# A change to a kernel

A Trainium2 kernel in Tile. Each change is traced through the code before it is run; then its result is given, and at the end why.

## The inputs

From the reference program:

~~~python
kernel_name = 'mk_pixart_seq_d1_seqx_r4_8f379d'
~~~

The reference program's inputs, by name, type and shape:

~~~text
x: float32 [8, 512, 256]
cond_1024: float32 [8, 256]
ctx_1024: float32 [8, 64, 256]
L0_xcond_ln_gamma: float32 [256]
L0_xcond_ln_beta: float32 [256]
L0_xcond_Wq: float32 [256, 256]
L0_xcond_Wk: float32 [256, 256]
L0_xcond_Wv: float32 [256, 256]
L0_xcond_router_W: float32 [768, 3]
L0_xcond_router_b: float32 [3]
L0_xcond_e_w1: float32 [3, 768, 512]
L0_xcond_e_b1: float32 [3, 512]
L0_xcond_e_w2: float32 [3, 512, 256]
L0_xcond_e_b2: float32 [3, 256]
L0_xcond_gate_w1: float32 [768, 256]
L0_xcond_gate_b1: float32 [256]
L0_xcond_gate_w2: float32 [256, 256]
L0_xcond_gate_b2: float32 [256]
L0_xcond_out_w: float32 [256, 256]
L0_xcond_out_b: float32 [256]
~~~

## The kernel

This version passes the check below. Parts that the changes do not touch are left out, as marked.

~~~python
from contextlib import ExitStack
import concourse.bass as bass
import concourse.tile as tile
from concourse import mybir
from concourse.masks import make_identity
from concourse._compat import with_exitstack
F32 = mybir.dt.float32
AF = mybir.ActivationFunctionType
ALU = mybir.AluOpType
AX = mybir.AxisListType
PSUM = bass.MemoryType.PSUM
@with_exitstack
# ... lines 13 to 36 left out
):
    nc = tc.nc
    P = 128
    B, T, H = x.shape
    CT = context.shape[1]
    E, C3, RH = e_w1.shape
    KH = H // P
    NT = T // P
    RC = RH // P
# ... lines 46 to 49 left out
    ED = E - 1
    NP = B // 2
    LN_EPS = 1e-5
    SCALE = float(H) ** -0.5
    const = ctx.enter_context(tc.tile_pool(name="const", bufs=1))
    dram = ctx.enter_context(tc.tile_pool(name="dram", bufs=2, space=bass.MemoryType.DRAM))
    setup = ctx.enter_context(tc.tile_pool(name="setup", bufs=2))
    xpool = ctx.enter_context(tc.tile_pool(name="xpool", bufs=2))
    npool = ctx.enter_context(tc.tile_pool(name="npool", bufs=2))
    work = ctx.enter_context(tc.tile_pool(name="work", bufs=2))
# ... lines 60 to 63 left out
    def bank(i, name):
        ps = psum.tile([P, 512], F32, tag=f"b{i}", name=name)
        bank_of[ps.name] = i
        return ps
# ... lines 68 to 79 left out
    def gpsimd_behind(column):
        nc.gpsimd.tensor_copy(behind_t, column)
# ... lines 82 to 84 left out
    TB = 32
    NH = T // 2
    NJ = NH // TB
    SIDES = [(i, h) for i in range(2) for h in range(2)]
# ... lines 89 to 94 left out
    def load_x(b):
# ... lines 96 to 141 left out
    for src, n in (
        (e_b1.rearrange("e (c p) -> (e c) p", p=P), NE),
        (gate_b1.rearrange("(c p) -> c p", p=P), KH),
        (ln_gamma.rearrange("(c p) -> c p", p=P), KH),
        (ln_beta.rearrange("(c p) -> c p", p=P), KH),
        (gate_b2.rearrange("(c p) -> c p", p=P), KH),
# ... lines 148 to 168 left out
    S1, S2, S4 = range(3)
    def load_first(g, part):
        src, n = (e_w1[g], RH) if g < E else (gate_w1, H)
# ... lines 172 to 177 left out
    def load_anchor(g):
        src = e_w1[g] if g < E else gate_w1
        nc.sync.dma_start(wa[g], rows_of(src[anchor, :]))
    def combine(a, sums, add):
        (a11, a12), (a21, a22) = a
        s1, s2, s4 = sums
        add(s1, a21, a22, ALU.add)
        add(s2, s1, a11, ALU.subtract)
        add(a21, a11, a21, ALU.subtract)
        add(s4, a12, s2, ALU.subtract)
# ... lines 188 to 209 left out
    QB = 32
# ... lines 211 to 229 left out
        for _ in range(n):
# ... lines 231 to 272 left out
        ps = bank(1, "ps_kq").rearrange("p (m n) -> p m n", n=H)
# ... lines 274 to 282 left out
        ps = bank(1 - m, f"ps_m_{m}")
# ... lines 284 to 289 left out
    def keep_keys(m):
        first = m0[:, m * B : (m + 1) * B]
# ... lines 292 to 298 left out
    def router_anchor():
        ps = bank(1, "ps_rb")
# ... lines 301 to 304 left out
        for k in range(KH):
            nc.tensor.matmul(
                ps[:ED, :B], rw2[:, k, :ED], beta_c[:, k : k + 1].to_broadcast([P, B]),
                start=False, stop=(k == KH - 1),
            )
        dst = rrow.rearrange("e (i j) -> e j i", i=2)
        src = ps[:ED, :B].rearrange("e (j i) -> e j i", i=2)
        nc.scalar.activation(dst, src, AF.Identity, bias=rb_c[:, 0:1])
    def store_router_anchor():
        nc.gpsimd.dma_start(rbd.rearrange("i j e -> e (i j)"), rrow)
    def load_router_column():
        nc.gpsimd.dma_start(
            rw_all.rearrange("p d e -> p (d e)"),
            router_W[:H, :].rearrange("d e -> (d e)").partition_broadcast(P),
        )
        nc.gpsimd.dma_start(gamma_all, ln_gamma.partition_broadcast(P))
    def router_column():
        nc.gpsimd.tensor_tensor(gg, rw_all[:, :, ED], rw_all[:, :, 0], ALU.subtract)
        nc.gpsimd.tensor_tensor(gg, gg, gamma_all, ALU.mult)
    def spread_router_bias():
        for i in range(2):
            nc.gpsimd.dma_start(
                rbias[row_half(i), :, :].rearrange("p j e -> p (j e)"),
                rbd[i].rearrange("j e -> (j e)").partition_broadcast(CT),
            )
    def store_router_rows(j):
        S["vrd", j] = dram.tile([2, ED, CT], F32, tag="vrd", name=f"vrd_{j}")
        for i in range(2):
            nc.gpsimd.dma_start(
                S["vrd", j][i].rearrange("e c -> c e"), S["vw", j][row_half(i), R0:]
            )
    def spread_router_rows(j):
        vrd = S.pop(("vrd", j))
        S["vr", j] = work.tile([P, ED, 2, TB], F32, tag="vr", name=f"vr_{j}", bufs=1)
        for i in range(2):
            nc.gpsimd.dma_start(
                S["vr", j][row_half(i), :, :, :].rearrange("p e g c -> p (e g c)"),
                vrd[i].rearrange("e c -> (e c)").partition_broadcast(CT),
            )
    abias = const.tile([P, NCH, B], F32, tag="abias", name="abias")
    ar = {}
    def turned(ps, rows_of_k, weights, first):
        for k in range(KH):
            w = weights[:, k, :].rearrange("p (c i f) -> p i c f", i=P // QB, f=QB)
            for i in range(P // QB):
                dst = ps[i * QB : (i + 1) * QB, first : first + weights.shape[2] // (P // QB)]
                nc.tensor.matmul(
                    dst.rearrange("p (c f) -> p c f", f=QB), rows_of_k[:, k, :], w[:, i, :, :],
                    start=(k == 0), stop=(k == KH - 1),
                )
    def anchor_rows(g):
        ps = bank(3, "ps_ar_e")[:, : KH * QB]
        turned(ps, condT, wa[g], 0)
        ar[g] = setup.tile([P, KH * QB], F32, tag="ar", name="ar_e", bufs=1)
        nc.vector.transpose(ar[g], ps)
    def late_anchors():
        ps = bank(7, "ps_ar")
# ... lines 362 to 364 left out
        blocks = work.tile([P, KH, T], F32, tag="xg", name="ar_blocks", bufs=1)[:, 0, :]
        n = E * P + KH * QB
        nc.vector.transpose(blocks[:, :n], ps[:, :n])
        for g in range(E):
            ar[g] = blocks[:, g * P : (g + 1) * P]
        ar["b2"] = blocks[:, E * P : n]
    def anchor_columns(g):
        n = RC if g < E else KH
        cs = slice(g * RC, g * RC + n)
        nc.vector.tensor_tensor(
            abias[:, cs, :],
            ar[g].rearrange("p (c b) -> p c b", b=QB)[:, :, :B],
            b1_c[:, cs].unsqueeze(2).to_broadcast([P, n, B]),
            ALU.add,
# ... lines 379 to 384 stand in the diff
    ow_sb = const.tile([P, KH, H], F32, tag="ow_sb", name="ow_sb")
    gw2_sb = const.tile([P, KH, H], F32, tag="gw2_sb", name="gw2_sb")
    gw2s = const.tile([P, 3, P], F32, tag="gw2s", name="gw2s")
    w2 = {}
    def load_blocks(dst, src, halved=0):
        for k, plane in enumerate(dst):
            for i in range(P // TB):
                lo = k * P + i * TB
                n = NH if k * (P // TB) + i < halved else T
                for t in range(0, T, n):
                    nc.sync.dma_start(
                        plane[i * TB : (i + 1) * TB, t : t + n].rearrange("r (j c) -> r j c", c=TB),
                        src[t : t + n, lo : lo + TB].rearrange("(j r) c -> r j c", r=TB),
                    )
    def late_scratch():
        scr = scratch(1, 1, "scr_wa")
        wa[1], wa[2] = by_k(scr[:, :HK], RH), by_k(scr[:, HK:], RH)
    def load_second(e):
        if e + 1 < E:
# ... lines 404 to 412 stand in the diff
        if u == 0:
            w2["T"] = [
                work.tile([P, T], F32, tag="r22", name="w2T_0", bufs=1),
                work.tile([P, 2, NJ, TB], F32, tag="w", name="w2T_1", bufs=1).rearrange(
                    "p g j c -> p (g j c)"
                ),
            ]
        for k in range(KH):
            nc.vector.transpose(
                w2["T"][u % 2][:, k * H : (k + 1) * H], w2[e][k][:, i * P : (i + 2) * P]
            )
    def second_layer(u):
        e, i = u // 2, 2 * (u % 2)
        ps = bank((4, 6, 7, 3)[u % 4], f"ps_w2o_{u}")
        for d in range(2):
            for k in range(KH):
                c = k * H + d * P
                nc.tensor.matmul(
                    ps[:, d * H : (d + 1) * H], w2["T"][u % 2][:, c : c + P], ow_sb[:, k, :],
                    start=(k == 0), stop=(k == KH - 1),
                )
        c = e * RC + i
# ... lines 435 to 440 stand in the diff
            [[a[:, :, k, i, :] for k in range(2)] for i in range(2)],
            [w2s[:, s, e * RC // 2 : (e + 1) * RC // 2, :] for s in (S1, S2, S4)],
            nc.gpsimd.tensor_tensor,
        )
    def second_bias():
        nc.vector.tensor_copy(b2o, ar["b2"].rearrange("p (i e) -> p i e", e=QB)[:, :, :E])
        for i in range(KH):
            nc.vector.tensor_scalar(
                b2o[:, i, 1:], b2o[:, i, 1:], b2o[:, i, 0:1], None, ALU.subtract
            )
        nc.vector.tensor_tensor(b2o[:, :, 0], b2o[:, :, 0], ob_c, ALU.add)
    S = {}
    def statistics(b, t0, t1):
        j, i = b // 2, b % 2
        if b % 2 == 0 and t0 == 0:
            S["mv", j] = work.tile([P, 2, NT, nc.vector.BN_AGGR_DIM], F32, tag="mv", name=f"mv_{j}")
            S["sd", j] = work.tile([P, 2, NT], F32, tag="sd", name=f"sd_{j}")
        for t in range(t0, t1):
            st = work.tile([P, nc.vector.BN_STATS_DIM], F32, tag="st", name=f"st_{b}_{t}")
            nc.vector.bn_stats(st, x_sb[b][:, t, :])
            nc.vector.bn_aggr(S["mv", j][:, i, t, :], st)
    def deviation(j, i):
        nc.scalar.activation(S["sd", j][:, i, :], S["mv", j][:, i, :, 1], AF.Sqrt, bias=eps_t)
    def normalize(b, t0=0, t1=NT):
        mv, sd = (S[n, b // 2][:, b % 2] for n in ("mv", "sd"))
        if t0 == 0:
            S["rstd", b] = work.tile([P, NT], F32, tag="rstd", name=f"rstd_{b}")
# ... lines 468 to 470 left out
        for t in range(t0, t1):
            nc.vector.tensor_scalar(
                xn[:, t, :], x_sb[b][:, t, :], mv[:, t, 0:1], rstd[:, t : t + 1], ALU.subtract, ALU.mult
            )
        S["xn", b] = xn
    def scale_x(dst, k, src, vector):
        if vector:
            nc.vector.tensor_scalar(
                dst, src, gamma_c[:, k : k + 1], beta_c[:, k : k + 1], ALU.mult, ALU.add
            )
        else:
            nc.scalar.activation(
                dst, src, AF.Identity, bias=beta_c[:, k : k + 1], scale=gamma_c[:, k : k + 1]
            )
    def transpose_x(b):
        S["nxT", b] = npool.tile([P, KH, T], F32, tag="nxT", name=f"nxT_{b}")
        for k in range(KH):
            pt = misc(f"pt_x_{b}_{k}")
            for t in range(NT):
# ... lines 490 to 493 left out
    def logits(j):
        if ("lg", j) not in S:
            S["lg", j] = work.tile([P, E, NJ], F32, tag="lg", name=f"lg_{j}")
            nc.gpsimd.memset(S["lg", j][:, 0, :], 0.0)
        return S["lg", j]
    def router_part(b, t0=0, t1=NT):
        j, a = b // 2, b % 2
        lg = logits(j)
        junk = work.tile([P, H], F32, tag="pv", name=f"junk_{b}", bufs=1)
        sums = lg[:, 2, a * NT : (a + 1) * NT]
        if j == 0:
            if t0 == 0:
                S["ls", b] = work.tile([P, NT], F32, tag="ls", name=f"ls_{b}")
            sums = S["ls", b]
        for t in range(t0, t1):
            nc.vector.scalar_tensor_tensor(
                junk, S["xn", b][:, t, :], 1.0, gg, ALU.mult, ALU.mult, accum_out=sums[:, t : t + 1]
            )
        if j == 0 and t1 == NT:
# ... lines 513 to 523 left out
    def regroup_x(b):
        xg = work.tile([P, KH, T], F32, tag="xg", name=f"xg_{b}", bufs=1)
        load_blocks([xg[:, k, :] for k in range(KH)], S["xd", b // 2][b % 2])
        S["xg", b] = xg
    def transpose_blocks(b):
        xg = S.pop(("xg", b))
# ... lines 530 to 534 left out
    def combine_x(j, engine, ts=range(4)):
        b11, b21, b12, b22 = (S["nxT", 2 * j + i][:, k, :] for i in range(2) for k in range(KH))
        if 0 in ts:
            S["T", j] = work.tile([P, 3, T], F32, tag="T", name=f"T_{j}", bufs=1)
        t1, t2, t4 = (S["T", j][:, i, :] for i in range(3))
        t3 = b12
        for i, (dst, p, q) in enumerate(((t1, b12, b11), (t2, b22, t1), (t3, b22, b12), (t4, b21, t2))):
# ... lines 542 to 544 left out
        ps = misc(f"ps_s_{j}")
# ... lines 546 to 556 left out
    def exponents(j):
        ps = S.pop(("ps_s", j))
# ... lines 559 to 568 left out
        if j == 0:
            nc.vector.tensor_tensor(w, w, by_token(mx), ALU.subtract)
            nc.scalar.activation(w, w, AF.Exp, scale=SCALE)
            return
        nmx = work.tile([P, NJ], F32, tag="nmx", name=f"nmx_{j}")
        nc.vector.tensor_scalar_mul(nmx, mx, -SCALE)
        for t in range(NJ):
            nc.scalar.activation(
                w[:, :, t, :], w[:, :, t, :], AF.Exp, bias=nmx[:, t : t + 1], scale=SCALE,
# ... lines 578 to 583 left out
    def by_token(a):
        return a.unsqueeze(1).unsqueeze(3).to_broadcast([P, 2, NJ, TB])
    def softmax(j):
        w, sm = S["w", j], S.pop(("sm", j))
        rs = work.tile([P, NJ], F32, tag="rs", name=f"rs_{j}")
        nc.vector.reciprocal(rs, sm)
        nc.vector.tensor_tensor(w, w, by_token(rs), ALU.mult)
    def turn_weights(j):
        wT, w = work.tile([P, T], F32, tag="wT", name=f"wT_{j}", bufs=1), S["w", j]
        S["wT", j] = wT
        nc.vector.transpose(wT, w.rearrange("p g j c -> p (g j c)"))
        for i, h in SIDES:
            nc.vector.transpose(
                wT[side(i, 1 - h), h * NH : (h + 1) * NH],
                w[side(i, h), 1 - h, :, :].rearrange("p j c -> p (j c)"),
            )
    def evidence_logits(j):
        w, vr = S["w", j], S["vr", j]
        S["le", j] = le = work.tile([P, ED, NJ], F32, tag="le", name=f"le_{j}")
        for e in range(ED):
            pv = work.tile([P, 2, NJ, TB], F32, tag="pv", name=f"pv_{j}_{e}", bufs=1)
            nc.vector.tensor_tensor(
                pv, w, vr[:, e, :, :].unsqueeze(2).to_broadcast([P, 2, NJ, TB]), ALU.mult
# ... lines 607 to 610 left out
    def router_logits(j):
        lg, le = S["lg", j], S.pop(("le", j))
        nc.vector.tensor_tensor(
            lg[:, 1:, :], lg[:, 1:, :], rbias[:, j, :].unsqueeze(2).to_broadcast([P, ED, NJ]), ALU.add
        )
        nc.vector.tensor_tensor(lg[:, 1:, :], le, lg[:, 1:, :], ALU.add)
        mx = work.tile([P, NJ], F32, tag="rmx", name=f"rmx_{j}")
        nc.vector.tensor_reduce(mx, lg.rearrange("p e j -> p j e"), AX.X, ALU.max)
        nc.vector.tensor_tensor(
            lg, lg, mx.unsqueeze(1).to_broadcast([P, E, NJ]), ALU.subtract
        )
    def router_exp(j):
        S["ex", j] = work.tile([P, E, NJ], F32, tag="ex", name=f"ex_{j}")
        nc.scalar.activation(S["ex", j], S.pop(("lg", j)), AF.Exp)
    pr = const.tile([P, TB], F32, tag="pr", name="pr")
    nc.gpsimd.memset(pr, 0.0)
    def router(j):
        ex = S.pop(("ex", j))
        sm = work.tile([P, NJ], F32, tag="rsm", name=f"rsm_{j}")
        nc.vector.tensor_reduce(sm, ex.rearrange("p e j -> p j e"), AX.X, ALU.add)
        rs = work.tile([P, NJ], F32, tag="rrs", name=f"rrs_{j}")
        nc.vector.reciprocal(rs, sm)
        nc.vector.tensor_tensor(
            pr[:, : E * NJ].rearrange("p (e j) -> p e j", j=NJ),
            ex, rs.unsqueeze(1).to_broadcast([P, E, NJ]), ALU.mult,
        )
    def spread_probabilities(j):
        n = E * NJ
        prT = work.tile([P, TB], F32, tag="prT", name=f"prT_{j}", bufs=1)
        nc.vector.transpose(prT, pr)
        pd = dram.tile([len(SIDES), E * NH], F32, tag="pd", name=f"pd_{j}")
        for q, (i, h) in enumerate(SIDES):
# ... lines 643 to 654 stand in the diff
        if ("vw", j) not in S and j > JS:
            S["vw", j] = w1[:, KH, :]
        elif ("vw", j) not in S:
            S["vw", j] = work.tile([P, R0 + ED], F32, tag="vw", name=f"vw_{j}", bufs=1)
        n0, n1 = (g * RH, (g + 1) * RH) if g < E else (G0, R0 + ED)
        vw = S["vw", j][:, n0:n1]
        ps = misc(f"ps_vw_{j}_{g}")[:, : n1 - n0]
        for k in range(KH):
            nc.tensor.matmul(
                ps,
                vT[:, k, j * 2 * CT : (j + 1) * 2 * CT],
                w1[:, KH + k, n0:n1],
                start=(k == 0),
                stop=(k == KH - 1),
            )
        copy(vw, ps)
        if whole and g < E:
            value_differences(j, g)
    def value_differences(j, g):
        odd = (w1[:, KH, :] if j > JS else S["vw", j])[CT:, g * RH : (g + 1) * RH]
        odd = odd.rearrange("p (q i c) -> p q i c", i=2, c=P)
        nc.vector.tensor_tensor(odd[:, :, 0, :], odd[:, :, 0, :], odd[:, :, 1, :], ALU.subtract)
    JS = NP - 2
    late_v = {}
    def block_rows(n):
        ctx_of = [slice((JS + i) * 2 * CT, (JS + i + 1) * 2 * CT) for i in range(2)]
        v = [[vT[:, k, ctx_of[i]] for k in range(KH)] for i in range(2)]
        free = [vT[:, k, i * P : (i + 1) * P] for k in range(KH) for i in range(2)]
        if n is None:
            (a11, a12), (a21, a22) = v
            s1, s2, s4, s3 = free
            for dst, p, m, op in (
                (s1, a21, a22, ALU.add), (s2, s1, a11, ALU.subtract),
                (s3, a11, a21, ALU.subtract), (s4, a12, s2, ALU.subtract),
            ):
                nc.vector.tensor_tensor(dst, p, m, op)
# ... lines 691 to 694 left out
    def block_columns(part):
        if part not in late_v:
            if part == 0:
                c0, n = 0, RH
                t4 = const.tile([P, RH], F32, tag="late_t4", name="late_t4")
                ts = ow_sb.rearrange("p k n -> p (k n)"), mr[:, :, : B // 2, :], t4
            else:
                c0, n = 2 * RH, RH // 2
# ... lines 703 to 706 left out
            late_v[part] = w, ts
        return late_v[part]
    def like(a, b):
        return a.rearrange("p (k n) -> p k n", k=KH) if len(b.shape) > 2 else a
    def late_difference(part, n):
        ((b11, b12), (b21, b22)), ts = block_columns(part)
        t1, t2, t4 = (t.rearrange("p k b c -> p k (b c)") if len(t.shape) > 3 else t for t in ts)
        dst, p, m = ((t1, b12, b11), (t2, b22, t1), (b12, b22, b12), (t4, b21, t2))[n]
        wide = next((a for a in (dst, p, m) if len(a.shape) > 2), dst)
        nc.vector.tensor_tensor(like(dst, wide) if len(dst.shape) == 2 else dst,
                                *(like(a, wide) if len(a.shape) == 2 else a for a in (p, m)), ALU.subtract)
    def late_product(part, n, ps, start=False):
        ((b11, b12), (b21, b22)), ts = block_columns(part)
        t1, t2, t4 = (t.rearrange("p k b c -> p k (b c)") if len(t.shape) > 3 else t for t in ts)
        rhs = {1: b11, 2: b21, 3: b22, 4: t4, 5: t1, 6: t2, 7: b12}[n]
        product(like(ps, rhs), block_rows(n), rhs, start)
    def late_homes(part):
        (c0, n) = (0, RH) if part == 0 else (2 * RH, RH // 2)
        first, second = S["vw", JS], w1[:, KH, :]
        return [a[:, c0 + i * n : c0 + (i + 1) * n] for a in (first, second) for i in range(2)]
    def late_values(part, banks):
# ... lines 728 to 731 left out
        def first():
# ... lines 733 to 746 left out
        def fourth():
            late_product(part, 4, u)
            nc.scalar.copy(late_homes(part)[2], u)
            late_product(part, 3, z)
            plus(late_homes(part)[1], z)
            for g in (0, 1) if part == 0 else (2,):
                value_differences(JS, g)
        return first, second, third, fourth
    GROUPS = (NE // 2, *range(NE // 2))
    U, Z, Y = {}, {}, {}
    last_half, finished = {}, {}
    def product(ps, lhsT, rhs, start=False):
        return nc.tensor.matmul(ps, lhsT, rhs, start=start, stop=True, skip_group_check=not start)
    def half_product(ps, lhsT, rhs, half, start, ts):
        prior_half, prior = last_half.get(ps.name, (half, None))
        if prior_half == half or start:
            ins = product(ps[:, ts], lhsT, rhs, start)
        else:
# ... lines 765 to 769 left out
            group = f"half_{tag}_{finished[tag][1]}"
# ... lines 771 to 773 left out
            ins = product(ps[:, ts], lhsT, rhs, start)
# ... lines 775 to 778 left out
    def chunk(n, i, d):
# ... lines 780 to 782 left out
        return S["h", i, c // RC][:, c % RC, :]
    def silu(j, n, i, d, src=None):
        c = 2 * GROUPS[n] + d
        h = chunk(n, i, d)
        nc.scalar.activation(
            h, h if src is None else src, AF.Silu, bias=abias[:, c, 2 * j + i : 2 * j + i + 1]
        )
    def add(n, i, d, part):
        h = chunk(n, i, d)
        nc.vector.tensor_tensor(h, h, part, ALU.add)
    def keep_part(n, i, d, part):
        nc.scalar.copy(chunk(n, i, d), part)
    def hidden(j, q, k, i):
        return S["h", i, 2 * q // RC][:, (2 * q + k) % RC, :]
    def nx_factors(j, n, which):
        return nx_operands(j, n, which)[1:]
    def nx_operands(j, n, which):
        q = GROUPS[n]
        c = 2 * q
        A, Bx, T_ = S["nxT", 2 * j], S["nxT", 2 * j + 1], S["T", j]
        def a(k, d):
            return w1[:, k, (c + d) * P : (c + d + 1) * P]
        dst, lhsT, rhs = {
            1: (U, a(0, 0), A[:, 0, :]),
            2: (Y, a(1, 0), A[:, 1, :]),
            3: (Z, ws[:, S4, q, :], Bx[:, 1, :]),
            4: (U, a(1, 1), T_[:, 2, :]),
            5: (Z, ws[:, S1, q, :], T_[:, 0, :]),
            6: (U, ws[:, S2, q, :], T_[:, 1, :]),
            7: (U, a(0, 1), Bx[:, 0, :]),
        }[which]
        return dst.get(n), lhsT, rhs
    def nx_product(j, n, which, start=False):
        product(*nx_operands(j, n, which), start=start)
    def weigh_chunk(j, m, i, d):
        q = GROUPS[m]
        if d is None:
            b12 = hidden(j, q, 0, 1)
# ... lines 821 to 827 stand in the diff
            for step in steps.get(point, ()):
                step()
        for i in range(2):
            for k in range(KH):
                S["hg", i, k] = hpool.tile([P, T], F32, tag=f"hg{i}{k}", name=f"hg_{2 * j + i}_{k}")
        U[n], Z[n], Y[n] = (bank(i, f"ps_{u}_{j}_{n}") for i, u in ((0, "u"), (2, "z"), (3, "y")))
        nx_product(j, n, 1, True)
        keep_part(n, 0, 0, U[n])
        run(1)
        nx_product(j, n, 5, True)
        keep_part(n, 1, 1, Z[n])
        run(5)
        nx_product(j, n, 2, True)
        nx_product(j, n, 6)
        keep_part(n, 1, 0, U[n])
        run(6)
        nx_product(j, n, 3)
        run(3)
        nx_product(j, n, 7)
        run("sums")
        add(n, 1, 1, U[n])
        run(7)
    SLOTS = (
        "Y.0 W.0 | vw",
        "P2.2 P5.2 | r a00.0",
# ... lines 853 to 857 left out
        "P2.3 P5.1 | st1.0 s10.0 st1.1 s01.0",
        "Y.2 P1.2 | st1.2",
        "P2.1 V.2 | st1.3 k00.2 g0 dev",
        "P6.1 P2.2 | g1",
        "P1.3 P3.2 | a00.2",
        "P6.2 P6.1 | g2 g3",
        "P3.2 P1.3 | k10.1 nm0.0",
        "Y.1 P5.3 | nm0.1 k00.3 nm0.2",
        "P5.1 Z.3 | nm0.3 xd0 s00.2 nm1.0 nm1.1",
        "Y.3 P6.2 | k11.1 nm1.2 nm1.3 xd1 xb0 xg xb1",
        "P7.1 P2.1 | w00.2 k10.2 lg0.0",
        "P5.3 P2.3 | a10.2",
        "P6.3 P7.1 | a00.1 s10.2 a00.3 k11.3",
        "P7.2 V.1 | a11.1 s00.1",
        "P1.4 P6.3 | w10.2 s00.3 w00.1",
        "Y.4 P7.2 | s11.1 w00.3 k10.3",
        "P1.6 P1.4 | a11.2",
        "U.1 P3.3 | w11.1 s11.2 lg0.1 k00.4",
# ... lines 876 to 878 left out
        "P6.4 P3.1 | s01.1 lg1.2 lg1.3",
        "P7.3 P4.2 | w01.1",
        "P3.1 P6.4 | df.2 s01.2",
        "P6.6 P7.3 | w01.2 k10.4 a10.1",
        "P3.3 P5.6 | a11.3 s10.1",
        "P1.5 P6.6 | a10.3 s11.3 w10.1",
        "P7.4 Z.6 | s10.3 w11.3 k10.6",
        "P2.4 P1.5 | w10.3",
        "P4.3 P5.5 | df.1 k00.5 df.3",
        "U.3 P2.4 | v0",
# ... lines 889 to 892 left out
        "P2.5 P7.6 | k10.5 k11.5 vs",
        "Y.5 P3.6 | a11.6",
# ... lines 895 to 898 left out
        "U.6 P3.5 | k11.4 a11.5",
# ... lines 900 to 908 left out
    LATE = (
# ... lines 910 to 913 left out
    HOME = {
# ... lines 915 to 1032 left out
    def half_layers(j):
        slots, late, home = (SLOTS, LATE, HOME) if j else (SLOTS_0, LATE_0, HOME_0)
        W = {}
        banks_of = {"U": U, "V": Z, "Y": Y, "Z": Z, "W": W}
        def target(kind, n):
            role = kind[0] if kind[0] != "P" else nx_role(kind)
            dst = banks_of[role]
# ... lines 1040 to 1047 left out
        def half(token, k):
            kind, n = token.split(".")
            n = int(n)
            dst, start = target(kind, n)
# ... lines 1052 to 1061 left out
        b0 = 2 * j + 2
# ... lines 1063 to 1136 left out
        for slot in slots:
# ... lines 1138 to 1148 left out
    TOP, BOTTOM = row_half(0), row_half(1)
    LOW, HIGH = slice(0, NH), slice(NH, T)
    def inner_tiles():
        first, second = (xpool.tile([P, NT, H], F32, tag="x", name=f"inner_{i}") for i in range(2))
        first, second = (t.rearrange("p t h -> p (t h)") for t in (first, second))
# ... lines 1154 to 1166 left out
    def inner_weights(steps):
        wide, narrow = S["wi"]
        add = nc.vector.tensor_tensor
        for p, step in steps:
            a11, a12, a21, a22 = inner_factors(p)
            s1, s4 = wide[TOP, p - 2], wide[BOTTOM, p - 2]
            s2 = narrow[TOP if p == 2 else BOTTOM]
# ... lines 1174 to 1194 left out
    def inner_x(j, steps):
        x2, x3 = (S["nxT", 2 * j + i][:, 1, :] if ("nxT", 2 * j + i) in S else None for i in range(2))
        c1, c2, c3 = S["in"]
        sub = lambda dst, p, q: nc.vector.tensor_tensor(dst, p, q, ALU.subtract)
        todo = {
# ... lines 1200 to 1218 left out
        def a(v):
            q = 2 * m + v
            return w1[:, 1, 2 * q * P : (2 * q + 1) * P] if p == 2 else ws[:, S4, q, :]
# ... lines 1222 to 1231 left out
    def last_half_layers(j):
# ... lines 1233 to 1259 left out
        def products(kind, n, part):
# ... lines 1261 to 1282 left out
            else:
                m, p = int(n), int(kind[1])
                s, half, ts = {
                    "I": ((5, 0, HIGH), (1, 0, LOW))[part], "J": (6, p - 2, LOW), "K": (7, 0, LOW),
                }[kind[0]]
                run_half(f"I{p}.{m}", half, *inner_product(j, p, m, s), ts)
        def quarters(p, m):
            return S["h", p - 2, m].rearrange("p r (a t) -> p (r a) t", t=NH)
        def step(token):
# ... lines 1292 to 1301 left out
            if kind[:2] in ("cA", "ms", "va", "vb"):
                p = int(kind[2])
                key, h = f"I{p}.{n}", quarters(p, n)
                if kind[0] == "c":
                    nc.scalar.copy(h[:, 0::5, :], read(key).rearrange("p (a t) -> p a t", t=NH))
                elif kind[0] == "m":
                    nc.gpsimd.memset(h[:, 4, :], 0.0)
                elif kind[1] == "a":
                    nc.vector.tensor_tensor(h[:, 1, :], read(key)[:, LOW], h[:, 5, :], ALU.add)
                else:
                    u3 = read(key)[:, LOW].unsqueeze(1).to_broadcast([P, 2, NH])
                    nc.vector.tensor_tensor(h[:, 4:6, :], u3, h[:, 4:6, :], ALU.add)
# ... lines 1314 to 1327 left out
            elif kind[0] == "a":
                role = {"a00": "Y", "a11": "U", "a10": "Z"}[kind]
                add(n, int(kind[1]), int(kind[2]), read(f"{role}.{n}"))
            else:
                i, d = int(kind[1]), int(kind[2])
                src = {"s01": "U"}.get(kind) if not n else {"s00": "Y", "s10": "X", "s01": "U"}.get(kind)
                silu(j, n, i, d, None if src is None else read(f"{src}.{n}"))
        for e in range(E):
            for i in range(2):
                S["h", i, e] = h_tile(i, e, f"h_{2 * j + i}_{e}")
        for token in ORDER_3.split():
            step(token)
        S["late", j] = [lambda t=tokens: [step(x) for x in t.split()] for tokens in LATE_3]
    gate_sums = {}
    def gate_differences(j, steps=range(4)):
        (b11, b12), (b21, b22) = [[S["hg", i, k] for i in range(2)] for k in range(2)]
        if 0 in steps:
            gate_sums[j] = [
                work.tile([P, T], F32, tag=tag, name=f"g_{name}_{j}", bufs=n)
                for name, tag, n in (("t2", "r21", 1), ("t3", "yb", 2), ("t4", "yb", 2))
            ]
        t2, t3, t4 = gate_sums[j]
        todo = ((b12, b12, b11), (t2, b22, b12), (t3, t2, b11), (t4, b21, t2))
# ... lines 1351 to 1358 stand in the diff
        hg = [[S["hg", i, k] for i in range(2)] for k in range(2)]
        (b11, b12), (b21, b22) = hg
        gw = [[gw2_sb[:, k, i * P : (i + 1) * P] for k in range(2)] for i in range(2)]
        def scratch_x(tag):
            return work.tile([P, T], F32, tag=tag, name=f"g_{tag}_{j}", bufs=1)
        def gate(k, i, src, part=None):
            if part is not None:
# ... lines 1366 to 1371 stand in the diff
        product(u, gw[0][0], b11, start=True)
        product(z, gw2s[:, S1, :], b12, start=True)
        finish, finish_silu, weigh_last = S.pop(("late", j))
        finish()
        nc.scalar.copy(g1, u)
        nc.scalar.copy(g22, z)
        run("first")
        spares(6, 7, 4)
        product(y, gw[0][1], b21, start=True)
        product(u, gw2s[:, S2, :], t2)
        nc.scalar.copy(g2, u)
        finish_silu()
        gate(0, 0, g1, y)
        run("second")
        product(z, gw2s[:, S4, :], b22)
        gate(0, 1, g2, z)
        run("third")
        run("values")
        product(u, gw[1][0], t3)
        gate(1, 1, g22, u)
        run("begin")
# ... lines 1393 to 1399 stand in the diff
            for q in range(NQ):
                product(ps, lhs(q), hidden(j, q, k, i), start=start and q == 0)
        def combo(s):
            return lambda q: w2s[:, s, q, :]
        def subtract(dst, other):
            (k, i), (k2, i2), (k3, i3) = dst, *other
            for e in range(E):
                d, p, m = (
                    S["h", ii, e].rearrange("p (q k) t -> p q k t", k=2)[:, :, kk, :]
                    for kk, ii in ((k, i), (k2, i2), (k3, i3))
                )
                nc.vector.tensor_tensor(d, p, m, ALU.subtract)
# ... lines 1412 to 1423 stand in the diff
            nc.vector.tensor_tensor(r, r, ps, ALU.add)
        def store(yb, i, row, ts, queues):
            rows_out = out[2 * j + row, ts, :].rearrange("(j r) c -> r j c", r=TB)
            for m in range(P // TB):
                lo = i * P + m * TB
                queues[m % len(queues)].dma_start(
                    rows_out[:, :, lo : lo + TB],
# ... lines 1431 to 1438 stand in the diff
            store(yb, i, row, slice(0, T), (nc.sync,))
        def finish_early(r, i, row):
            xb = S["xb", 2 * j + row][:, i, :]
            yb = work.tile([P, T], F32, tag="yb", name=f"yb_{2 * j + row}_{i}")
            nc.vector.transpose(yb, xb)
            nc.vector.tensor_tensor(r, r, S["hg", row, i], ALU.mult)
            nc.vector.tensor_tensor(r, r, yb, ALU.add)
        def gated(ps, i, row, ts):
            g = S["hg", row, i][:, ts]
            nc.vector.tensor_tensor(g, ps, g, ALU.mult)
            return g
        def finish_late(r, ps, i, row):
            g = gated(ps, i, row, slice(0, T))
# ... lines 1452 to 1457 stand in the diff
        ug = u
        u, y, z = (bank(i, f"ps_{n}2_{j}") for i, n in ((1, "u"), (3, "y"), (5, "z")))
        experts(u, lambda q: a(q, 0, 0), 0, 0, start=True)
        product(ug, gw[1][1], t4)
        gate(1, 0, ug)
        keep(r11, u)
        run("P1")
        experts(z, combo(S1), 0, 1, start=True)
        subtract((0, 1), ((1, 1), (0, 1)))
        keep(r22, z)
# ... lines 1468 to 1487 stand in the diff
            run("P4")
            return
        def turn_rest(r):
            rest = work.tile([P, 2, NT, P], F32, tag="xg", name="rest", bufs=1)
            for n, part in enumerate((S["hg", 0, 0], r)):
                pt = misc(f"pt_rest_{n}")
                for t in range(NT):
                    ts = slice(t * P, (t + 1) * P)
                    nc.tensor.transpose(pt[:, ts], part[:, ts], ident)
                nc.scalar.copy(rest[:, n, :, :].rearrange("p t c -> p (t c)"), pt)
            return rest
        def token_experts(ps, t):
            for q in range(NQ):
                product(ps, hidden(j, q, 1, 0)[:, t * P : (t + 1) * P], a(q, 0, 1), start=q == 0)
        def finish_rows(y, rest, ps, t, queue):
            nc.vector.tensor_tensor(y, ps, rest[:, 0, t, :], ALU.mult)
            nc.vector.tensor_tensor(y, y, rest[:, 1, t, :], ALU.add)
            queue.dma_start(out[2 * j, t * P : (t + 1) * P, :P], y)
        subtract((0, 1), ((1, 0), (0, 1)))
        experts(z, combo(S4), 1, 1)
        finish_early(r11, 0, 0)
        finish_early(r21, 1, 0)
        finish(r12, z, 0, 1)
        experts(u, lambda q: a(q, 1, 0), 0, 0)
        finish(r22, u, 1, 1)
        rest = turn_rest(r11)
        experts(u, lambda q: a(q, 1, 1), 0, 1)
        tokens = [bank(b, f"ps_tokens_{b}")[:, :P] for b in (2, 0, 5, 3)]
        for t in range(NT):
            token_experts(tokens[t], t)
        finish_late(r21, u, 1, 0)
        y = work.tile([P, NT, P], F32, tag="yb", name="y_rows")
        for t in range(NT):
            finish_rows(y[:, t, :], rest, tokens[t], t, nc.sync if t % 2 else nc.scalar)
    with tc.manual_schedule(engines=None):
# ... lines 1523 to 1528 left out
        for dst, src in late_rows:
            nc.scalar.dma_start(dst, src)
        nc.sync.dma_start(wq_sb, rows_of(Wq))
        load_table(AF.Sqrt)
        load_x(0)
        load_x(1)
# ... lines 1535 to 1550 left out
        statistics(0, 0, NT)
# ... lines 1552 to 1554 left out
        statistics(1, 0, NT)
# ... lines 1556 to 1587 left out
        def end_softmax():
            sum_weights(0)
            softmax(0)
            gpsimd_behind(S["w", 0][:, 0, 0, 0:1])
# ... lines 1592 to 1607 left out
        for j in range(NP):
            within, between = {}, {}
            def put(where, n, step, *args):
                where.setdefault(n, []).append(lambda: step(*args))
            spares(7, 5)
            if j == 0:
                spares(4, 5, 1)
                copies = []
                def value_product(g):
                    value_weights(0, g, lambda *args: copies.append(args), False)
                def copy_values():
                    nc.scalar.copy(*copies.pop(0))
# ... lines 1620 to 1624 left out
                put(within, 3, copy_values)
                put(within, "sums", end_softmax)
                put(within, 7, value_product, 2)
                put(within, 7, copy_values)
                put(within, 7, end_setup)
            elif j < JS:
                put(within, 3, value_weights, j, 1, nc.scalar.copy, False)
            elif j == JS:
                first, second, third, fourth = late_values(1, (6, 5, 7))
                put(within, 1, first)
                put(within, 5, second)
                put(within, 6, lambda third=third: third()())
                put(within, 7, fourth)
# ... lines 1638 to 1645 stand in the diff
                    put(between, "third", inner_weights, ((3, 3), (3, 4)))
                    put(between, "P1", inner_x, j + 1, ("x1",))
                put(between, "begin", transpose_blocks, b0)
                put(between, "gate", regroup_x, b1)
                put(between, "values", value_weights, j + 1, E)
                put(between, "begin", store_router_rows, j + 1)
                put(between, "begin", spread_router_rows, j + 1)
# ... lines 1653 to 1659 stand in the diff
                if j + 1 == JS:
                    put(between, "P6", lambda: late.append(late[2]()))
                put(between, "P6", exponents, j + 1)
                if j + 1 == JS:
                    put(between, "P6", lambda: late.pop()())
                    for n in range(4):
                        put(between, "P6", late_difference, 1, n)
                put(between, "P6", combine_x, j + 1, nc.gpsimd)
                if j + 1 < JS:
                    put(between, "P6", value_weights, j + 1, 2)
                elif j + 1 == JS:
                    def late_start():
                        late[:] = late_values(0, (0, 2, 4))
                    put(between, "P1", late_start)
                    put(between, "P5", lambda: late[0]())
                put(between, "P7", softmax, j + 1)
                if j + 1 < JS:
                    put(between, "P7", value_weights, j + 1, 0)
                put(between, "P7", evidence_logits, j + 1)
                put(between, "P7", router_logits, j + 1)
                if j + 1 == JS:
                    put(between, "P7", lambda: late[3]())
                put(between, "P3", turn_weights, j + 1)
                put(between, "P3", router_exp, j + 1)
            gate_layer(j, within)
            (half_layers if j + 1 < NP else last_half_layers)(j)
            outputs(j, between)
# ... lines 1687 to 1694 left out
def kernel(**inputs):
# ... lines 1696 to 1702 left out
    for name in _INS:
        a = _np.ascontiguousarray(inputs[name])
        arrays[f"in_{name}_dram"] = a
        args.append(nc.dram_tensor(f"in_{name}_dram", a.shape, _mybir.dt.from_np(a.dtype), kind="ExternalInput").ap())
    for i, (shape, dtype) in enumerate(_OUTS):
        dt = _mybir.dt.from_np(_np.dtype(dtype))
        args.append(nc.dram_tensor(f"out_{i}_dram", shape, dt, kind="ExternalOutput").ap())
# ... lines 1710 to 1714 left out
~~~

## The check

Each version is built for the chip and then run in the instruction-level simulator with its race detector on. The run must end, and the outputs must be finite and agree with the reference within bounds. A version can fail by a data race, a semaphore race, a deadlock, NaN or inf, wrong values, a read of memory that it has not written, or a refusal by the build. The simulator fills memory that was never written with NaN and refuses most reads of bytes that still belong to an earlier tile. Tile gives a tile its slot at its first write; tiles of one tag take their slots in the order in which the code first writes them, while other ready work may be reordered; a deadlock over slots is found when the kernel is built.

## Change 1, to the kernel above

~~~diff
--- before.py
+++ after.py
@@ -379,6 +379,8 @@
         )
     w2o = const.tile([P, NE, H], F32, tag="w2o", name="w2o")
     w2s = const.tile([P, 3, NE // 2, P], F32, tag="w2s", name="w2s")
+    HC = P // 2
+    wsub = const.tile([P, 2, 3, E, HC], F32, tag="wsub", name="wsub")
     b2o = const.tile([P, KH, E], F32, tag="b2o", name="b2o")
     b2T = const.tile([P, KH, QB], F32, tag="b2T", name="b2T")
     nc.gpsimd.memset(b2T, 0.0)
@@ -404,9 +406,8 @@
             block = xpool.tile([P, KH, RH], F32, tag="xb", name=f"w2_{e}")
             w2[e] = [block[:, k, :] for k in range(KH)]
         else:
-            w2[e] = [
-                work.tile([P, RH], F32, tag=tag, name=f"w2_{e}_{tag}", bufs=1) for tag in ("r11", "r12")
-            ]
+            block = wsub.rearrange("p a s e c -> p (a s e c)")
+            w2[e] = [block[:, k * RH : (k + 1) * RH] for k in range(KH)]
         load_blocks(w2[e], e_w2[e])
     def transpose_second(u):
         e, i = u // 2, 2 * (u % 2)
@@ -435,6 +436,55 @@
         nc.scalar.copy(w2o[:, c : c + 2, :].rearrange("p c n -> p (c n)"), ps)
         if i:
             combine_second(e)
+        if u == 2 * E - 1:
+            for p in (2, 3):
+                combine(sub_weights(p), sub_sums(p), nc.gpsimd.tensor_tensor)
+    def sub_weights(p):
+        if p == 3:
+            w = w2s[:, S4].rearrange("p (e v) c -> p v e c", v=2)
+        else:
+            w = w2o[:, 1::2, (p == 4) * P : (p == 4) * P + P].rearrange("p (e v) c -> p v e c", v=2)
+        return [[w[:, v, :, i * HC : (i + 1) * HC] for v in range(2)] for i in range(2)]
+    def sub_sums(p):
+        return [wsub[:, p == 3, s] for s in (S1, S2, S4)]
+    def sub_blocks(j, p):
+        k, i = {2: (1, 0), 3: (1, 1), 4: (0, 1)}[p]
+        return [
+            [[S["h", i, e][:, 2 * v + k, t * NH : (t + 1) * NH] for e in range(E)] for t in range(2)]
+            for v in range(2)
+        ]
+    def sub_temps(j):
+        if j == JS:
+            rest = late_v[0][1][2]
+            chunks = [S["vw", j][:, c * NH : (c + 1) * NH] for c in range(7)]
+        else:
+            tiles = [xpool.tile([P, NT, H], F32, tag="x", name=f"sub_{j}_{n}") for n in range(2)]
+            chunks = [t[:, c, :] for t in tiles for c in range(NT)]
+            rest = None
+        assert NH == H
+        if rest is not None:
+            chunks.append(rest[:, :NH])
+        S["sub", j] = {3: [chunks[:E], chunks[E : 2 * E]]}
+        return chunks[2 * E :]
+    def more_temps(j, chunks):
+        last = work.tile([P, KH, T], F32, tag="xg", name=f"sub_{j}", bufs=1).rearrange("p k t -> p (k t)")
+        chunks = chunks + [last[:, c * NH : (c + 1) * NH] for c in range(4)]
+        S["sub", j][2] = chunks[:E], chunks[E : 2 * E]
+    def sub_step(j, p, n):
+        (b11, b12), (b21, b22) = sub_blocks(j, p)
+        t1, t2 = S["sub", j][p]
+        dst, a, b = {1: (t1, b12, b11), 2: (t2, b22, t1), 3: (b12, b22, b12), 4: (b21, b21, t2)}[n]
+        for e in range(E):
+            nc.gpsimd.tensor_tensor(dst[e], a[e], b[e], ALU.subtract)
+    def sub_operands(j, p, n):
+        (a11, a12), (a21, a22) = sub_weights(p)
+        s1, s2, s4 = sub_sums(p)
+        (b11, b12), (b21, b22) = sub_blocks(j, p)
+        t1, t2 = S["sub", j][p]
+        return {
+            1: (a11, b11), 2: (a12, b21), 3: (s4, b22), 4: (a22, b21),
+            5: (s1, t1), 6: (s2, t2), 7: (a21, b12),
+        }[n]
     def combine_second(e):
         a = w2o[:, e * RC : (e + 1) * RC, :].rearrange("p (q k) (i c) -> p q k i c", k=2, i=2)
         combine(
@@ -643,12 +693,19 @@
             nc.gpsimd.dma_start(
                 pd[q].rearrange("(n c) -> n c", c=TB), prT[q * TB : q * TB + n, :]
             )
-        S["pb", j] = work.tile([P, 2, 2, E, NH], F32, tag="pb", name=f"pb_{j}", bufs=1)
+        first = [work.tile([P, T], F32, tag=f"r1{i + 1}", name=f"pb0_{j}_{i}", bufs=1) for i in range(2)]
+        rest = work.tile([P, 2, 2, ED, NH], F32, tag="pb", name=f"pb_{j}", bufs=1)
+        for i in range(2):
+            nc.gpsimd.dma_start(by_side(first[i]), pd[2 * i : 2 * i + 2, :NH].partition_broadcast(P))
         for i in range(2):
             nc.gpsimd.dma_start(
-                S["pb", j][:, i].rearrange("p h e t -> p h (e t)"),
-                pd[2 * i : 2 * i + 2].partition_broadcast(P),
-            )
+                rest[:, i].rearrange("p h e t -> p h (e t)"),
+                pd[2 * i : 2 * i + 2, NH:].partition_broadcast(P),
+            )
+        S["pb", j] = first, rest
+    def probabilities(j, i, e):
+        first, rest = S["pb", j]
+        return rest[:, i, :, e - 1, :] if e else by_side(first[i])
     def by_side(flat):
         return flat.rearrange("p (h t) -> p h t", h=2)
     def value_weights(j, g, copy=nc.scalar.copy, whole=True):
@@ -821,7 +878,7 @@
             nc.vector.tensor_tensor(b12, b12, hidden(j, q, 0, 0), ALU.subtract)
         else:
             h = by_side(hidden(j, q, d, i))
-            nc.vector.tensor_tensor(h, h, S["pb", j][:, i, :, 2 * q // RC, :], ALU.mult)
+            nc.vector.tensor_tensor(h, h, probabilities(j, i, 2 * q // RC), ALU.mult)
     def gate_layer(j, steps):
         n = 0
         def run(point):
@@ -1351,8 +1408,13 @@
         for n in steps:
             dst, p, m = todo[n]
             nc.vector.tensor_tensor(dst, p, m, ALU.subtract)
+    SUB_BANKS = ((0, 2, 7), (6, 7, 2), (0, 2, 4))
     def outputs(j, steps):
         last = j == NP - 1
+        if last:
+            for p in (2, 3):
+                (a11, _), (a21, _) = sub_weights(p)
+                nc.gpsimd.tensor_tensor(a21, a11, a21, ALU.subtract)
         def run(point):
             for step in steps.get(point, ()):
                 step()
@@ -1366,6 +1428,10 @@
                 nc.vector.tensor_tensor(hg[k][i], src, part, ALU.add)
                 src = hg[k][i]
             nc.scalar.activation(hg[k][i], src, AF.Sigmoid, bias=gb2_c[:, k : k + 1])
+        if not last:
+            chunks = sub_temps(j)
+            for n in (1, 2):
+                sub_step(j, 3, n)
         t2, t3, t4 = gate_sums.pop(j)
         g1, g2, g22 = scratch_x("r11"), scratch_x("r12"), scratch_x("r22")
         u, z, y = (bank(i, f"ps_g{n}_{j}") for n, i in (("u", 0), ("z", 2), ("y", 4)))
@@ -1393,7 +1459,6 @@
         weigh_last()
         run("gate")
         NQ = NE // 2
-        pb = S["pb", j]
         def a(q, i, k):
             return w2o[:, 2 * q + k, i * P : (i + 1) * P]
         def experts(ps, lhs, k, i, start=False):
@@ -1412,12 +1477,12 @@
         def bias_sum(role, i, row):
             r = work.tile([P, T], F32, tag=role, name=f"{role}_{j}", bufs=1)
             nc.scalar.activation(
-                by_side(r), pb[:, row, :, 1, :], AF.Identity, bias=b2o[:, i, 0:1],
+                by_side(r), probabilities(j, row, 1), AF.Identity, bias=b2o[:, i, 0:1],
                 scale=b2o[:, i, 1:2],
             )
             for e in range(2, E):
                 nc.vector.scalar_tensor_tensor(
-                    by_side(r), pb[:, row, :, e, :], b2o[:, i, e : e + 1], by_side(r), ALU.mult, ALU.add
+                    by_side(r), probabilities(j, row, e), b2o[:, i, e : e + 1], by_side(r), ALU.mult, ALU.add
                 )
             return r
         def keep(r, ps):
@@ -1431,8 +1496,10 @@
                     yb[m * TB : (m + 1) * TB, ts].rearrange("r (j c) -> r j c", c=TB),
                 )
         def finish(r, ps, i, row):
+            nc.vector.tensor_tensor(r, r, ps, ALU.add)
+            finish_sum(r, i, row)
+        def finish_sum(r, i, row):
             yb = work.tile([P, T], F32, tag="yb", name=f"yb_{2 * j + row}_{i}")
-            nc.vector.tensor_tensor(r, r, ps, ALU.add)
             nc.vector.tensor_tensor(r, r, S["hg", row, i], ALU.mult)
             nc.vector.transpose(yb, r)
             nc.gpsimd.tensor_tensor(yb, yb, S["xb", 2 * j + row][:, i, :], ALU.add)
@@ -1452,6 +1519,54 @@
             nc.vector.tensor_tensor(r, r, g, ALU.add)
             nc.vector.transpose(g, r)
             store(g, i, row, slice(0, T), (nc.scalar, nc.sync))
+        def split_products(r2, r3, y, z):
+            chains = {p: bank(b, f"ps_sub{p}_{j}") for p, b in zip((2, 3), SUB_BANKS[j])}
+            fifth = bank(SUB_BANKS[j][2], f"ps_sub5_{j}")
+            g2, g3, rest = (hidden(j, q, 0, 0) for q in range(3))
+            home = {
+                (2, 2): y[TOP, LOW], (2, 3): y[TOP, HIGH], (2, 4): y[BOTTOM, LOW], (2, 5): y[BOTTOM, HIGH],
+                (3, 2): z[TOP, LOW], (3, 3): z[TOP, HIGH], (3, 4): z[BOTTOM, LOW],
+                (3, 5): fifth[BOTTOM, HIGH],
+                **{(2, n): chains[2][BOTTOM, LOW] for n in (1, 6, 7)},
+                **{(3, n): chains[3][TOP, LOW] for n in (1, 6, 7)},
+            }
+            fresh = {(2, 1), (3, 1), (2, 2), (2, 3), (2, 4), (2, 5), (3, 5)}
+            def pair(*which):
+                todo = [(home[w], *sub_operands(j, *w), w in fresh) for w in which]
+                for e in range(E):
+                    for ps, lhs, rhs, first in todo:
+                        product(ps, lhs[:, e, :], rhs[e], start=first and e == 0)
+            def both(dst):
+                return dst.rearrange("p (h t) -> p h t", h=2)
+            def twice(src):
+                return src.unsqueeze(1).to_broadcast([HC, 2, NH])
+            u2, u3 = home[2, 1], home[3, 1]
+            add = nc.vector.tensor_tensor
+            pair((2, 5), (2, 2))
+            nc.scalar.copy(rest[TOP, LOW], home[2, 5])
+            sub_step(j, 2, 4)
+            pair((2, 1), (3, 2))
+            nc.scalar.copy(g2[TOP, LOW], u2)
+            sub_step(j, 3, 4)
+            finish_sum(r22, 1, 1)
+            pair((3, 5), (3, 1))
+            nc.scalar.copy(g3[TOP, LOW], u3)
+            pair((2, 6), (2, 3))
+            nc.scalar.copy(g2[TOP, HIGH], u2)
+            nc.scalar.copy(rest[BOTTOM, HIGH], home[3, 5])
+            nc.scalar.copy(rest[TOP, HIGH], home[3, 5])
+            add(r2[TOP, HIGH], r2[TOP, HIGH], rest[TOP, LOW], ALU.add)
+            pair((2, 4), (3, 6))
+            nc.scalar.copy(g3[TOP, HIGH], u3)
+            add(r3[:, HIGH], r3[:, HIGH], rest[:, HIGH], ALU.add)
+            add(r2, r2, y, ALU.add)
+            pair((2, 7), (3, 3))
+            nc.scalar.copy(both(g2[BOTTOM, :]), twice(u2))
+            pair((3, 4), (3, 7))
+            nc.scalar.copy(both(g3[BOTTOM, :]), twice(u3))
+            finish(r2, g2, 0, 0)
+            add(r3, r3, z, ALU.add)
+            finish(r3, g3, 0, 1)
         r11, r22, r12, r21 = (
             bias_sum(f"r{i + 1}{row + 1}", i, row) for i, row in ((0, 0), (1, 1), (0, 1), (1, 0))
         )
@@ -1468,20 +1583,27 @@
         run("P8")
         subtract((0, 0), ((0, 1), (0, 0)))
         run("P5")
+        if not last:
+            more_temps(j, chunks)
+            for n in (1, 2):
+                sub_step(j, 2, n)
+            sub_step(j, 3, 3)
         experts(u, combo(S2), 0, 1)
-        keep(r12, u)
-        gpsimd_behind(r12[:, 0:1])
+        if last:
+            keep(r12, u)
+        else:
+            u2 = work.tile([P, T], F32, tag="yb", name=f"u2_{j}")
+            nc.scalar.copy(u2, u)
+        gpsimd_behind((r12 if last else u2)[:, 0:1])
         run("P6")
-        if j + 1 < NP:
-            experts(y, lambda q: a(q, 0, 1), 1, 0, start=True)
-            finish(r11, y, 0, 0)
-            run("P2")
+        if not last:
             subtract((0, 1), ((1, 0), (0, 1)))
+            sub_step(j, 2, 3)
             experts(u, lambda q: a(q, 1, 0), 0, 0)
-            finish(r22, u, 1, 1)
+            keep(r22, u)
             run("P7")
-            experts(z, combo(S4), 1, 1)
-            finish(r12, z, 0, 1)
+            keep(r12, u2)
+            split_products(r11, r12, y, z)
             run("P3")
             experts(u, lambda q: a(q, 1, 1), 0, 1)
             finish(r21, u, 1, 0)
@@ -1638,8 +1760,8 @@
             if j + 1 < NP:
                 b0, b1 = 2 * j + 2, 2 * j + 3
                 if j + 2 < NP:
-                    put(between, "begin", load_x, b0 + 2)
-                    put(between, "begin", load_x, b1 + 2)
+                    put(between, "P3", load_x, b0 + 2)
+                    put(between, "P3", load_x, b1 + 2)
                 else:
                     put(between, "first", inner_weights, ((3, 1), (2, 1), (2, 2), (2, 4)))
                     put(between, "second", inner_weights, ((3, 2), (2, 3)))
@@ -1653,7 +1775,8 @@
                 put(between, "P8", transpose_blocks, b1)
                 if j == JS:
                     put(between, "P8", inner_x, j + 1, ("x4",))
-                    put(between, "P5", inner_x, j + 1, ("d1", "d2", "d3", "d4", "x2", "x3"))
+                    put(between, "P5", inner_x, j + 1, ("d1", "d2", "d3", "d4"))
+                    put(between, "P6", inner_x, j + 1, ("x2", "x3"))
                 if j + 1 == JS:
                     put(between, "P6", lambda: late[1]())
                 put(between, "P6", scores, j + 1)
~~~

### Trace

1. The diff, hunk by hunk.
- `wsub` is added: `[P,2,3,E,64]`, a const buffer.
- `w2[E-1]` moves from tags `r11`/`r12` into `wsub`.
- `second_layer` gains a `combine` for p=2,3. Helpers `sub_*` and `more_temps` are added, using tags `x` and `xg`, `S["vw", JS]` and `late_t4`.
- `pb` shrinks to ED experts. Expert 0 moves to two tiles of tags `r11`/`r12`, reached through `probabilities`.
- `outputs` gets early `sub_step`s, an undo step for the last pair, `u2` in tag `yb`, and `split_products` on `SUB_BANKS`.
- `load_x` moves from "begin" to "P3", and `inner_x` x2/x3 move from "P5" to "P6".

2. Shapes. The `part` cases give experts (0,1) and (2,), so E=3. The assert `NH == H` and the chunk counts fit T=512, H=256, RH=512, RC=4, NE=12, NQ=6. `wsub` holds 6·3·64 = 1152 floats, and `w2[2]` needs 2·512 = 1024. It fits.

3. Space. `wsub` adds 4608 B per partition. `pb` goes from 2·2·3·256·4 = 12288 B to 8192 B. Net growth is 512 B. The total cannot be formed from the printed pools, so only that small growth stands against the build.

4. Does `combine` clobber `w2[2]` before it is read? `transpose_second(4)` and `(5)` read it; `second_layer(4)` and `(5)` consume their results, and only then is `wsub` rewritten. Tile's dependencies order the gpsimd writes after the vector reads. The order of the calls is in left-out lines.

5. Does the in-place step `add(a21, a11, a21, ALU.subtract)` harm other uses of `w2o` and `w2s[S4]`? p=2 touches odd rows, columns 0 to 127, which is `a(q,0,1)`. p=3 touches S4. At u=5 `combine_second(2)` has already run, so its sums used the original values. Pairs 0 to 2 read these weights only through `sub_operands`. The last pair reads them whole, and `nc.gpsimd.tensor_tensor(a21, a11, a21, ALU.subtract)` gives a11-(a11-a21) = a21 beforehand. It holds.

6. Expert 0 probabilities. `by_side(first[i])` is `[P,2,256]`, and the source `pd[2*i:2*i+2, :NH]` broadcasts to the same shape. The rest is 2×512 from `NH:`, read as `e-1`. `bias_sum` starts at e=1, so it never needs `first`. Every byte is written before use.

7. Tags `r11`/`r12` have one slot each. Order per pair: `pb0`, then `g1`/`g2`, then `bias_sum`. `g1` is written after `finish()` but before `weigh_last()`. Could `weigh_last` read `first`? That would make a slot cycle, since the scalar copy would wait for a vector read that needs a later silu. Expert 0 is n=1,2 by `GROUPS`; printed slots weigh `w00.2`, `w10.2`, `w01.2` and `w11.1` well before the end, while n=4,5,6 come last. `LATE` itself, and LATE_3 for the last pair, are left out, so this closes only as far as the printed lines go.

8. Early `sub_step(j,3,1)` and `(j,3,2)` read `S["h",1,e]` at k=1 before `weigh_last`. Would an unweighted (1,1) chunk be used? Printed tokens show `a11.6` just after `Y.5`, and `w11.1`, `w11.3`; the final ones are in left-out lines. No printed line puts a (1,1) chunk into the late part.

9. Temporaries. For j=0,1 two `x` tiles give 8 chunks: 6 for p=3, 2 left. `more_temps` adds 4 from `xg`, making 6 for p=2. `xg` is last used by `transpose_blocks(b1)` at "P8", before P5. Next `x` tiles come from `load_x` at "P3", after `split_products`, so slot order follows code order. At j=2 the chunks are 7·256 = 1792 columns of `vw` plus half of `late_t4`; value weights for pair 3 live in `w1[:, KH, :]`. Left-out LATE steps reading `vw` cannot be checked.

10. In-place timing of the hidden blocks. `sub_step(j,3,3)` rewrites (1,1) after `subtract((0,1), ((1,1),(0,1)))`. `sub_step(j,2,3)` rewrites (1,0) after `subtract((0,1), ((1,0),(0,1)))`. `sub_step(j,2,4)` follows product (2,2), and `(j,3,4)` follows (3,2), the readers of the old b21. Consistent.

11. Algebra. For p=2: top-left P1+P2, top-right P1+P6+P5+P3, bottom-left P1+P6+P7+P4, bottom-right P1+P6+P7+P5. `y` holds P2,P3,P4,P5; `rest[TOP, LOW]` supplies P5 to top-right; `g2` holds the chain. With `t4 = b21 - t2` the sign of P4 is plus. For p=3, P5 reaches both HIGH quarters through `rest`. `r11` gets p=2, and `r12` gets p=3 plus `u2`, matching the removed `finish(r11, y)` and `finish(r12, z)`.

12. PSUM bits. `y` TOP LOW starts, finishes, then TOP HIGH starts: the second clear covers bank × top quadrants, and the Trainium skill's PSUM page says `first_mm` clears bits and not data. P2 is already complete. Bottom LOW after bottom HIGH is the same. Chains in TOP or BOTTOM of separate banks take 1, 6, 7 undisturbed. `z` accumulates onto bits set by its `start=True` product. (3,5) is fresh in its own bank.

13. PSUM slots. Banks 0,2,7 / 6,7,2 / 0,2,4 avoid u=1, y=3, z=5. For j=1 the late values in 0,2,4 end at "P7", before `split_products` writes bank 2. Copies between halves run on ScalarE with 64 partitions at starts 0 and 64; Tile serializes same-bank accesses of different engines.

14. `yb` has two slots: `t3`, `t4`, then `u2`, then `finish_sum(r22)`. `keep(r12, u2)` precedes `split_products`, so `u2` frees before the second output needs its slot. No cycle.

15. `g2`, `g3` and `rest` overwrite `hidden(q,0,0)` for q=0,1,2. Its last reader, `experts(u, ... a(q,1,0), 0, 0)`, precedes; the later `a(q,1,1)` product reads (0,1). Removed `run("P2")` has no printed `put`. The x2/x3 steps still come before `scores` and `combine_x`.

16. Weighing: no printed line yields a certain fault. Open risks are the late tokens (steps 7 to 9) and 512 B of space. The riskiest new access is the early read of (1,1), with only the printed slot order to support it. For the tracked buffers, the `subtract`/`sub_step` order closes the in-place writes. The forecast is a pass.

Verdict before the run: it passes the check (chance of passing: 73 in 100).

### Result

The version passed the check. It also gave the right result on a Trainium2 chip.

## Why change 1 passed

A near version deadlocked:

~~~text
DeadlockException: Deadlock detected!
Tile xg_3_1088 (needed by I-1089, InstDMACopy from kernel.py::397) is waiting for a slot of tag 'xg' of pool 'work' (bufs=1); all of that tag's slots are held by sub_0_1032.
If the tiles on a line above must be live at the same time, raise bufs= for their tag or give some of them another tag.
  line 1822, in kernel: with _tile.TileContext(nc) as tc:
~~~

From that version to this one (the hunks that bear on the fault; 5 others are left out):

~~~diff
--- before.py
+++ after.py
@@ -463,11 +463,12 @@
             rest = None
         assert NH == H
-        last = work.tile([P, KH, T], F32, tag="xg", name=f"sub_{j}", bufs=1).rearrange("p k t -> p (k t)")
-        chunks += [last[:, c * NH : (c + 1) * NH] for c in range(4)]
         if rest is not None:
             chunks.append(rest[:, :NH])
-        S["sub", j] = {
-            p: [chunks[6 * n + E * t : 6 * n + E * t + E] for t in range(2)] for n, p in enumerate((3, 2))
-        }
+        S["sub", j] = {3: [chunks[:E], chunks[E : 2 * E]]}
+        return chunks[2 * E :]
+    def more_temps(j, chunks):
+        last = work.tile([P, KH, T], F32, tag="xg", name=f"sub_{j}", bufs=1).rearrange("p k t -> p (k t)")
+        chunks = chunks + [last[:, c * NH : (c + 1) * NH] for c in range(4)]
+        S["sub", j][2] = chunks[:E], chunks[E : 2 * E]
     def sub_step(j, p, n):
         (b11, b12), (b21, b22) = sub_blocks(j, p)
@@ -1428,5 +1430,5 @@
             nc.scalar.activation(hg[k][i], src, AF.Sigmoid, bias=gb2_c[:, k : k + 1])
         if not last:
-            sub_temps(j)
+            chunks = sub_temps(j)
             for n in (1, 2):
                 sub_step(j, 3, n)
@@ -1456,7 +1458,4 @@
         run("begin")
         weigh_last()
-        if not last:
-            for n in (1, 2):
-                sub_step(j, 2, n)
         run("gate")
         NQ = NE // 2
@@ -1583,8 +1585,15 @@
         run("P5")
         if not last:
+            more_temps(j, chunks)
+            for n in (1, 2):
+                sub_step(j, 2, n)
             sub_step(j, 3, 3)
         experts(u, combo(S2), 0, 1)
-        keep(r12, u)
-        gpsimd_behind(r12[:, 0:1])
+        if last:
+            keep(r12, u)
+        else:
+            u2 = work.tile([P, T], F32, tag="yb", name=f"u2_{j}")
+            nc.scalar.copy(u2, u)
+        gpsimd_behind((r12 if last else u2)[:, 0:1])
         run("P6")
         if not last:
~~~

The change could most easily have broken at the single slot of tag `xg`. The new scratch for the p=2 temporaries takes that tag with `bufs=1`, and the tag also serves `regroup_x`, whose tile for the next pair is put at "gate" and read by `transpose_blocks(b1)` at "P8".

In the near version `sub_temps` allocated that scratch, and `sub_step(j, 2, n)` wrote it after `weigh_last()` and before `run("gate")`. Its last readers are the p=2 products in `split_products`, after "P7". The message names exactly this: `xg_3` waits for a slot held by `sub_0`. The "P8" step needs `xg_3`, and the work that would free `sub_0` comes later in the code, whose order `tc.manual_schedule(engines=None)` keeps on each engine, so neither could go on; that second half is read from the code, since the message names only the slot.

Here `more_temps(j, chunks)` and the two steps stand after `run("P5")`, hence after `run("P8")`, where `transpose_blocks` pops and reads `xg`. The scratch is first written after that reader, and is dead before the next pair's tile of the tag. The deciding rule comes from the message, the stated Tile rule and `tc.manual_schedule(engines=None)`: one slot, handed on in first-write order, freed after the last access, while each engine keeps the written order.

The near version never became a program; this one passed both the simulator and the chip.

The trace in hindsight. Step 9 decided it: "`xg` is last used by `transpose_blocks(b1)` at "P8", before P5" is the ordering whose absence deadlocked the near version, though step 16 ranked the early (1,1) read as riskier.

Step 15's "The x2/x3 steps still come before `scores` and `combine_x`" is true of the order of the `put` calls.


Steps 4, 7, 8 and 9 rested on left-out lines. The result settles that no slot cycle arises on `r11`/`r12`, that the early reads give right values, and that the 512 B of growth fits.

To carry over. When a change puts scratch into a one-slot tag, place its first write after the last reader of the tag's previous tile, and check that its own last reader comes before the tag's next tile is needed.
